# A change to a kernel

A Trainium2 kernel in Tile for eight cores. Each change is traced through the code before it is run; then its result is given, and at the end why.

## The inputs

From the reference program:

~~~python
kernel_name = 'mk_adj_ffn_d1_adj_r2_f2d2fd'
~~~

The reference program's inputs, by name, type and shape, before any split over the cores:

~~~text
x: bfloat16 [10000, 128]
adj: bfloat16 [10000, 10000]
L0_gnn_item_feat: bfloat16 [10000, 128]
L0_gnn_W_item: bfloat16 [128, 128]
L0_gnn_b_item: bfloat16 [128]
L0_gnn_W_user: bfloat16 [128, 128]
L0_gnn_b_user: bfloat16 [128]
L0_ffn_W_ih: bfloat16 [512, 128]
L0_ffn_W_hh: bfloat16 [512, 128]
L0_ffn_b_ih: bfloat16 [512]
L0_ffn_b_hh: bfloat16 [512]
L0_ffn_W_lin: bfloat16 [2, 128]
L0_ffn_b_lin: bfloat16 [2]
L0_ffn_fw_att: bfloat16 [1, 128]
L0_ffn_bw_att: bfloat16 [1, 128]
~~~

## The kernel

This version passes the check below.

~~~python
import numpy as np
import ml_dtypes
import concourse.bass as bass
import concourse.tile as tile
from concourse import mybir
from concourse.expressions_rust import smin
from concourse.replica_groups import get_cc_xor_peer_info
ACT = mybir.ActivationFunctionType
ALU = mybir.AluOpType
BF = mybir.dt.bfloat16
F32 = mybir.dt.float32
U32 = mybir.dt.uint32
L = 20
K = 64
BATCH = [(4, 4)] * 3 + [(2, 2)] * 3 + [(1, 2)] * 2
STARTS = [min(63 * r, 436) for r in range(8)]
FIRST = [0] + [1] * 6 + [63 * 6 + 64 - 436]
TOL = 2.0 ** -6
HB = 8
W = 17
SOFT = 8
GSC = [0.5, 0.5, 1.0, 0.5]
def act(n):
    return 0.055 + 0.00083 * n
def dve(n):
    return 0.07 + 0.00104 * n
def pool(n):
    return 0.12 + 0.0021 * n
class Sched:
    def __init__(self):
        self.free, self.ev, self.res, self.chains = {}, {}, {}, []
        self.end = 0.0
    def add(self, gen, prio, t=0.0):
        c = dict(gen=gen, prio=prio, t=t, eng=None, req=None, dead=False)
        self.chains.append(c)
        self._next(c, None)
    def _next(self, c, val):
        try:
            c["req"] = c["gen"].send(val)
        except StopIteration:
            c["dead"] = True
    def signal(self, key, t=None):
        self.ev[key] = self.end if t is None else t
    def pool(self, name, bufs):
        self.res[name] = dict(bufs=bufs, n=0, rel={})
    def release(self, name, k):
        self.res[name]["rel"][k] = self.end
    def run(self):
        while True:
            self.chains = [c for c in self.chains if not c["dead"]]
            if not self.chains:
                return
            moved = False
            for c in sorted(self.chains, key=lambda c: (-c["prio"], c["t"])):
                while not c["dead"] and c["req"][0] != "op":
                    r = c["req"]
                    if r[0] == "wait":
                        if r[1] not in self.ev:
                            break
                        if self.ev[r[1]] > c["t"]:
                            c["t"], c["eng"] = self.ev[r[1]], None
                        self._next(c, None)
                    else:
                        p = self.res[r[1]]
                        k = p["n"]
                        if k >= p["bufs"] and k - p["bufs"] not in p["rel"]:
                            break
                        if k >= p["bufs"] and p["rel"][k - p["bufs"]] > c["t"]:
                            c["t"], c["eng"] = p["rel"][k - p["bufs"]], None
                        p["n"] += 1
                        self._next(c, (r[2](), k))
                    moved = True
            best = None
            for c in self.chains:
                if c["dead"] or c["req"][0] != "op":
                    continue
                _, eng, cost = c["req"]
                lat = (0.0 if eng == "PE" else 0.127) if c["eng"] == eng else 0.2 if c["eng"] == "PE" else 0.15
                c["s"] = max(c["t"] + lat, self.free.get(eng, 0.0))
                if best is None or c["s"] < best["s"]:
                    best = c
            if best is None:
                if moved:
                    continue
                raise RuntimeError([c["req"][:2] for c in self.chains])
            slack = min(0.3, best["req"][2])
            for c in self.chains:
                if not c["dead"] and c["req"][0] == "op" and c["req"][1] == best["req"][1] and c["prio"] > best["prio"] and c["s"] <= best["s"] + slack:
                    best = c
            _, eng, cost = best["req"]
            self.end = best["s"] + cost
            self.free[eng] = best["t"] = self.end
            best["eng"] = eng
            self._next(best, None)
def op(eng, cost):
    return ("op", eng, cost)
def wait(key):
    return ("wait", key)
def acq(name, make):
    return ("acq", name, make)
def input_shard_spec():
    return {}
def _tables():
    ident = np.eye(128, dtype=np.float32)
    cen = ident - 1.0 / 128
    avg = np.full((128, 128), 1.0 / 128, np.float32)
    core = np.zeros((8, 128), np.float32)
    for r in range(8):
        core[r, 0:8] = (np.arange(8) < r)
        core[r, 8:8 + K] = np.where(np.arange(K) >= FIRST[r], 0.0, -1e30)
    return np.concatenate([ident, cen, avg], 1).astype(ml_dtypes.bfloat16), core
def kernel(tc, ins, outs):
    nc = tc.nc
    out = outs[0]
    V, S, G, PE, SY = nc.vector, nc.scalar, nc.gpsimd, nc.tensor, nc.sync
    sqtab, coretab = _tables()
    t_sq = nc.inline_tensor(sqtab, name="sqtab")
    t_core = nc.inline_tensor(coretab, name="coretab")
    pid = SY.partition_id()
    row0 = SY.snap(smin(pid * 63, 436) * L, min_val=0, max_val=436 * L)
    pidx = SY.snap(pid, min_val=0, max_val=7)
    adjw = ins["adj"][bass.ds(row0, K * L), :]
    from contextlib import ExitStack
    with ExitStack() as es:
        cst = es.enter_context(tc.sbuf_pool(name="cst", bufs=1))
        big = es.enter_context(tc.sbuf_pool(name="big", bufs=1))
        wrk = es.enter_context(tc.sbuf_pool(name="wrk", bufs=2))
        ps_m = es.enter_context(tc.psum_pool(name="ps_m", bufs=2))
        ps_a = es.enter_context(tc.psum_pool(name="ps_a", bufs=2))
        ps_z = es.enter_context(tc.psum_pool(name="ps_z", bufs=2))
        E = mybir.EngineType
        fixed = es.enter_context(ExitStack())
        fixed.enter_context(tc.manual_schedule(engines={E.PE, E.DVE, E.Activation, E.Pool, E.SP}))
        NEWT = V
        pida = G.partition_id()
        pidx2 = G.snap(pida, min_val=0, max_val=7)
        N = L * K
        I32 = mybir.dt.int32
        feat = ins["L0_gnn_item_feat"]
        sq = cst.tile([128, 384], BF, name="sq")
        S.dma_start(out=sq[:], in_=t_sq[:, :])
        wnat = cst.tile([128, 10, 128], BF, name="wnat")
        S.dma_start(out=wnat[:, 0, :], in_=ins["L0_gnn_W_item"][:, :])
        xr = cst.tile([128, 10, 128], BF, name="xr")
        SY.dma_start(out=xr[:], in_=ins["x"][bass.ds(row0, K * L), :].rearrange("(p j) d -> p j d", j=10))
        bi = cst.tile([128, 128], BF, name="bi")
        S.dma_start(out=bi[:], in_=ins["L0_gnn_b_item"][:].partition_broadcast(128))
        Fr = big.tile([128, 40, 256], BF, name="Fr")
        for h in range(4):
            for q in range(4):
                a, b = 10 * h, min(10 * h + 10, 39)
                SY.dma_start(out=Fr[32 * q:32 * q + 32, a:b, :],
                             in_=feat[2500 * q + 64 * a:2500 * q + 64 * b, :].rearrange("(c j s) d -> j c (s d)", j=32, s=2))
        G.memset(Fr[:, 39, :], 0.0)
        for q in range(4):
            G.dma_start(out=Fr[32 * q:32 * q + 2, 39, :],
                        in_=feat[2500 * q + 2496:2500 * q + 2500, :].rearrange("(j s) d -> j (s d)", s=2))
        bu8 = cst.tile([128, 1], BF, name="bu8")
        G.dma_start(out=bu8[:], in_=ins["L0_gnn_b_user"][:].unsqueeze(1))
        zero = cst.tile([128, 512], BF, name="zero")
        V.memset(zero[:], 0.0)
        bcol = cst.tile([128, 8], BF, name="bcol")
        G.dma_start(out=bcol[:, 0:4], in_=ins["L0_ffn_b_ih"][:].rearrange("(j p) -> p j", j=4))
        G.dma_start(out=bcol[:, 4:8], in_=ins["L0_ffn_b_hh"][:].rearrange("(j p) -> p j", j=4))
        late = cst.tile([128, 8], BF, name="late")
        G.dma_start(out=late[:, 0:2], in_=ins["L0_ffn_W_lin"][:, :].rearrange("l h -> h l"))
        G.dma_start(out=late[:, 2:3], in_=ins["L0_ffn_fw_att"][:, :].rearrange("o h -> h o"))
        G.dma_start(out=late[:, 3:4], in_=ins["L0_ffn_bw_att"][:, :].rearrange("o h -> h o"))
        G.dma_start(out=late[:, 4:6], in_=ins["L0_ffn_b_lin"][:].partition_broadcast(128))
        pieces = []
        t0 = 0
        for b, (tb, nf) in enumerate(BATCH):
            nb = 40 // nf
            for f in range(nf):
                pieces.append(dict(b=b, t0=t0, tb=tb, f=f, last=f == nf - 1, blk0=f * nb, nb=nb,
                                   f0=64 * nb * f, f1=min(64 * nb * (f + 1), 2500), w=64 * nb))
            t0 += tb
        def load(p):
            w, tb = p["w"], p["tb"]
            raw = p["raw"]
            rv = raw[:, 0:tb * 2 * w].rearrange("p (t g f) -> p t g f", t=tb, g=2)
            n = p["f1"] - p["f0"]
            if n < w:
                G.memset(rv[:, :, :, n:w], 0.0)
            for q in range(4):
                src = adjw[:, 2500 * q + p["f0"]:2500 * q + p["f1"]].rearrange("(g k t) f -> k t g f", g=2, t=L)
                if tb == 1:
                    SY.dma_start(out=rv[32 * q:32 * q + 32, 0, :, 0:n], in_=src[:, p["t0"]])
                else:
                    for g in range(2):
                        SY.dma_start(out=rv[32 * q:32 * q + 32, :, g, 0:n], in_=src[:, p["t0"]:p["t0"] + tb, g])
        SY.dma_start(out=wnat[:, 1, :], in_=ins["L0_gnn_W_user"][:, :])
        SY.dma_start(out=wnat[:, 2:6, :], in_=ins["L0_ffn_W_ih"][:, :].rearrange("(j p) d -> p j d", p=128))
        SY.dma_start(out=wnat[:, 6:10, :], in_=ins["L0_ffn_W_hh"][:, :].rearrange("(j p) d -> p j d", p=128))
        core = cst.tile([128, 8], F32, name="core")
        G.dma_start(out=core[:], in_=t_core[bass.ds(pidx2, 1), 0:8].squeeze(0).partition_broadcast(128))
        maskf = cst.tile([128, K], F32, name="maskf")
        G.dma_start(out=maskf[:], in_=t_core[bass.ds(pidx2, 1), 8:8 + K].squeeze(0).partition_broadcast(128))
        idb, cen, avg = sq[:, 0:128], sq[:, 128:256], sq[:, 256:384]
        bi4 = cst.tile([128, 512], BF, name="bi4")
        for j in range(4):
            S.copy(bi4[:, 128 * j:128 * j + 128], bi[:])
        idft = cst.tile([128, 128], F32, name="idf")
        G.tensor_copy(idft[:], idb)
        idf = idft[:]
        onf = cst.tile([128, 128], F32, name="onf")
        V.memset(onf[:], 1.0)
        hE = cst.tile([128, K + 1], BF, name="hE")
        V.memset(hE[:], 0.0)
        CE = cst.tile([128, K + 1], F32, name="CE")
        V.memset(CE[:], 0.0)
        wl = cst.tile([128, 2, 128], BF, name="wl")
        V.memset(wl[:], 1.0)
        G1 = [cst.tile([128, 4 * K], F32, name=f"gp{i}") for i in range(2)]
        V.memset(G1[0][:, 3 * K:4 * K], 0.0)
        wT = cst.tile([128, 10, 128], BF, name="wT")
        sd = Sched()
        for nm, b in (("m", 2), ("acc", 2), ("zA", 2), ("zB", 2), ("ft", 3), ("raw", 4), ("rawl", 2), ("tr", 3), ("w", 1)):
            sd.pool(nm, b)
        psm = lambda n, dt=F32: acq("m", lambda: ps_m.tile([128, n], dt, name="m"))
        zt = lambda nm, n: acq(nm, lambda: ps_z.tile([128, n], F32, name=nm))
        for h in range(4):
            sd.signal(("F", h), 13.2 + 2.0 * h)
        hS = big.tile([128, 80, 128], BF, name="hS")
        xT = cst.tile([128, N], BF, name="xT")
        xhu = cst.tile([128, N], BF, name="xhu")
        fts = {}
        def weight(j):
            p, k = yield psm(128, BF)
            yield op("PE", 0.07)
            PE.transpose(p[:], wsub[:, j - 2, :] if 2 <= j < 6 else wnat[:, j, :], idb)
            yield op("Activation", 0.17)
            S.activation(wT[:, j, :], p[:], ACT.Copy, scale=1.0 if j < 2 else GSC[j - 2] if j < 6 else 0.5 * GSC[j - 6])
            sd.release("m", k)
            sd.signal(("w", j))
        def featT(par):
            for c4 in range(par, 20, 2):
                yield wait(("F", c4 // 5))
                ft, kf = yield acq("ft", lambda: wrk.tile([128, 512], BF, name="ft", bufs=3))
                nm = "acc" if par else "m"
                p, k = yield acq(nm, lambda: (ps_a if par else ps_m).tile([128, 512], BF, name=nm))
                yield op("PE", 0.27)
                for j in range(4):
                    bl = c4 * 4 + j
                    PE.transpose(p[:, 128 * j:128 * j + 128], Fr[:, bl // 2, 128 * (bl % 2):128 * (bl % 2) + 128], idb)
                if c4 >= HB and c4 % 4 == 3:
                    yield op("DVE", 0.331)
                    V.tensor_copy(ft[:], p[:])
                else:
                    yield op("Activation", 0.478)
                    S.copy(ft[:], p[:])
                sd.release(nm, k)
                fts[c4] = ft, kf
                sd.signal(("ft", c4))
        def featM(par):
            nm = "zB" if par else "zA"
            yield wait(("w", 0))
            for c4 in range(par, 20, 2):
                yield wait(("ft", c4))
                ft, kf = fts[c4]
                hp, k = yield zt(nm, 512)
                late_ = c4 >= HB
                yield op("PE", 0.54 if late_ else 0.27)
                if late_:
                    PE.matmul(hp[:], avg, bi4[:], start=True, stop=False)
                for j in range(4):
                    PE.matmul(hp[:, 128 * j:128 * j + 128], ft[:, 128 * j:128 * j + 128], wT[:, 0, :], start=not late_, stop=(j == 3 or not late_))
                sd.release("ft", kf)
                o = hS[:, 4 * c4:4 * c4 + 4, :].rearrange("p a d -> p (a d)")
                if late_:
                    yield op("Activation", 0.478)
                    S.copy(o, hp[:])
                else:
                    yield op("DVE", 0.6)
                    V.tensor_tensor(o, hp[:], bi4[:], ALU.add)
                sd.release(nm, k)
                sd.signal(("h", c4))
        vt = cst.tile([128, 4, 10], F32, name="vt")
        mean = cst.tile([128, 10], F32, name="mean")
        xc_ = cst.tile([128, 10, 128], BF, name="xc_")
        x2_ = cst.tile([128, 10, 128], BF, name="x2_")
        wide = lambda a: a.unsqueeze(2).broadcast_to([128, 10, 128])
        def newton(v, y, a, c, cost):
            yield op("DVE", cost)
            V.tensor_scalar(y.bitcast(I32), v.bitcast(I32), -0.5, float(0x5f3759df), ALU.mult, ALU.add)
            for _ in range(2):
                yield op("DVE", cost)
                V.tensor_tensor(a, y, y, ALU.mult)
                yield op("DVE", cost)
                V.scalar_tensor_tensor(c, v, -0.5, a, ALU.mult, ALU.mult)
                yield op("DVE", cost)
                V.scalar_tensor_tensor(y, c, 1.5, y, ALU.add, ALU.mult)
        def stats():
            yield op("DVE", 1.4)
            V.reduce_sum(mean[:], xr[:], axis=mybir.AxisListType.X)
            yield op("DVE", 0.08)
            V.tensor_scalar(mean[:], mean[:], 1.0 / 128, None, ALU.mult)
            yield op("Pool", 2.8)
            G.tensor_tensor(xc_[:], xr[:], wide(mean[:]), ALU.subtract)
            yield op("Pool", 2.8)
            G.tensor_tensor(x2_[:], xc_[:], xc_[:], ALU.mult)
            yield op("DVE", 1.4)
            V.reduce_sum(vt[:, 0, :], x2_[:], axis=mybir.AxisListType.X)
            yield op("DVE", 0.08)
            V.tensor_scalar(vt[:, 0, :], vt[:, 0, :], 1.0 / 128, 1e-5, ALU.mult, ALU.add)
            yield from newton(*(vt[:, i, :] for i in range(4)), 0.08)
            yield op("Pool", 2.8)
            G.tensor_tensor(xc_[:], xc_[:], wide(vt[:, 1, :]), ALU.mult)
            sd.signal("xc")
        def users(src, dst, key):
            for j0 in range(0, 10, 4):
                n = min(4, 10 - j0)
                p, k = yield psm(512, BF)
                yield op("PE", 0.07 * n)
                for j in range(n):
                    PE.transpose(p[:, 128 * j:128 * j + 128], src[:, j0 + j, :], idb)
                for u in range(2):
                    yield op("Activation", act(64 * n))
                    c = K * (10 * u + j0)
                    S.copy(dst[:, c:c + K * n].rearrange("p (j k) -> p j k", k=K),
                           p[:, 0:128 * n].rearrange("p (j k u) -> p u j k", u=2, k=K)[:, u])
                sd.release("m", k)
            sd.signal(key)
        def user_rows():
            yield from users(xr, xT, "xT")
            yield wait("xc")
            yield from users(xc_, xhu, "xhu")
        latef = cst.tile([128, 8], F32, name="latef")
        cc_ = cst.tile([128, 8], F32, name="cc_")
        wsub = cst.tile([128, 4, 128], BF, name="wsub")
        bu = cst.tile([128, 1], F32, name="bu")
        mask = cst.tile([128, K], BF, name="mask")
        dfw = cst.tile([128, 128], BF, name="dfw")
        dinc = cst.tile([128, 128], BF, name="dinc")
        coef = cst.tile([128, 8], F32, name="coef")
        def consts():
            yield op("Pool", 1.3)
            G.tensor_tensor(wsub[:], wnat[:, 2:6, :], wnat[:, 2:6, 127:128].broadcast_to([128, 4, 128]), ALU.subtract)
            yield op("Pool", 0.13)
            G.tensor_tensor(wsub[:, :, 127:128], bcol[:, 0:4].unsqueeze(2), bcol[:, 4:8].unsqueeze(2), ALU.add)
            for j in range(1, 10):
                yield from weight(j)
            sd.signal("w")
            yield op("Pool", 0.1)
            G.tensor_copy(bu[:], bu8[:])
            sd.signal("ind")
            yield op("Pool", 0.2)
            G.tensor_copy(mask[:], maskf[:])
            yield op("Pool", 0.1)
            G.tensor_copy(latef[:, 0:6], late[:, 0:6])
            for o, a, sc in ((0, (4, 5), 2.0), (1, (2, 3), 0.5)):
                yield op("DVE", 0.1)
                V.tensor_scalar(cc_[:, o:o + 1], latef[:, a[0]:a[0] + 1], latef[:, a[1]:a[1] + 1], sc, ALU.subtract, ALU.mult)
            yield op("DVE", 0.1)
            V.tensor_scalar(cc_[:, 2:3], latef[:, 3:4], 0.5, None, ALU.mult)
            yield op("DVE", 0.1)
            V.tensor_scalar(cc_[:, 3:4], latef[:, 2:3], -0.5, None, ALU.mult)
            for i in range(2):
                yield op("DVE", 0.2)
                V.tensor_scalar(wl[:, i, :], wl[:, i, :], latef[:, i:i + 1], [-1.0, 1.0][i], ALU.mult, ALU.mult)
            yield op("DVE", 0.2)
            V.tensor_scalar(dfw[:], idf, cc_[:, 3:4], None, ALU.mult)
            yield op("DVE", 0.2)
            V.tensor_scalar(dinc[:], idf, cc_[:, 1:2], None, ALU.mult)
            yield op("DVE", 0.2)
            V.tensor_scalar(coef[:], core[:], cc_[:, 1:2], cc_[:, 2:3], ALU.mult, ALU.add)
            sd.signal("consts")
        X1p = cst.tile([128, 10, K, 2], BF, name="X1p")
        Hb = cst.tile([128, 10, K, 2], BF, name="Hb")
        W2 = cst.tile([128, 10, K, 2], BF, name="W2")
        In = cst.tile([128, 10, K, 2], BF, name="In")
        tots = cst.tile([128, L], F32, name="tots")
        pre = cst.tile([128, 2], F32, name="pre")
        V.memset(pre[:], 0.0)
        V.memset(tots[:], 0.0)
        late_sum = [cst.tile([128, K], F32, name=f"late_sum{i}") for i in range(L - W)]
        lead = cst.tile([128, K, 2], BF, name="lead")
        G.memset(lead[:], 0.0)
        inr = [cst.tile([128, K], F32, name=f"inr{i}") for i in range(2)]
        def at(tl, t, a=0, b=K):
            return tl[:, t % 10, a:b, t // 10]
        xh = cst.tile([128, N], BF, name="xh")
        G.memset(xh[:], 1.0)
        GA = [cst.tile([128, 128], F32, name=f"ga{i}") for i in range(2)]
        GB = [cst.tile([128, 128], F32, name=f"gb{i}") for i in range(2)]
        hp1 = [cst.tile([128, K], BF, name=f"hp1_{i}") for i in range(2)]
        accs = {}
        def loads():
            T = 22.1
            for i, p in enumerate(pieces):
                nm = "rawl" if p["last"] else "raw"
                p["raw"], p["rk"] = yield acq(nm, lambda: big.tile([128, 5120], BF, name=nm, bufs=2 if p["last"] else 4))
                yield op("SP", 0.0)
                load(p)
                T = max(T, sd.end) + p["tb"] * 64 * 4 * (p["f1"] - p["f0"]) * 2 / 332e3
                sd.signal(("raw", i), T + 1.8)
        def turns():
            unit = 640
            for i, p in enumerate(pieces):
                yield wait(("raw", i))
                p["tr"], p["tk"] = yield acq("tr", lambda: wrk.tile([128, 5120], BF, name="tr", bufs=3))
                for u in range(p["tb"] * p["w"] // unit):
                    yield op("DVE", 0.735)
                    V.transpose(p["tr"][:, 2 * unit * u:2 * unit * (u + 1)].bitcast(U32),
                                p["raw"][:, 2 * unit * u:2 * unit * (u + 1)].bitcast(U32))
                sd.release("rawl" if p["last"] else "raw", p["rk"])
                sd.signal(("tr", i))
        def mms():
            for i, p in enumerate(pieces):
                n = K * p["tb"]
                yield wait(("tr", i))
                if p["f"] == 0:
                    acc, ka = yield acq("acc", lambda: ps_a.tile([128, 256], F32, name="acc"))
                    accs[p["b"]] = acc, ka
                acc, ka = accs[p["b"]]
                tr = p["tr"][:, 0:p["tb"] * 2 * p["w"]].rearrange("p (g f) -> p g f", f=p["w"])
                for c in range(p["nb"]):
                    bl = p["blk0"] + c
                    if i < 4:
                        yield wait(("h", bl // 2))
                    for s in range(2):
                        yield op("PE", 0.131 * n / 256 + 0.004)
                        mv = tr[:, :, 64 * c:64 * c + 64].rearrange("p g (i s) -> p g i s", s=2)[:, :, :, s]
                        PE.matmul(acc[:, 0:n], hS[:, 2 * bl + s, :], mv, start=(p["f"] == 0 and c == 0 and s == 0), stop=False)
                sd.release("tr", p["tk"])
                if p["last"]:
                    yield wait("xhu")
                    yield wait(("w", 1))
                    yield op("PE", 0.131 * n / 256)
                    PE.matmul(acc[:, 0:n], wT[:, 1, :], xhu[:, K * p["t0"]:K * p["t0"] + n], start=False, stop=True)
                    sd.signal(("acc", p["b"]))
        def newton_pool(hv, y, a, m):
            cols = [slice(i, i + 1) for i in range(m)]
            yield op("Pool", 0.15)
            G.tensor_scalar(y.bitcast(I32), hv.bitcast(I32), -0.5, float(0x5f3759df - 2 ** 30 - 2 ** 22), ALU.mult, ALU.add)
            for _ in range(2):
                yield op("Pool", 0.15 * m)
                for c in cols:
                    G.tensor_scalar(a[:, c], y[:, c], y[:, c], hv[:, c], ALU.mult, ALU.mult)
                yield op("Pool", 0.15 * m)
                for c in cols:
                    G.tensor_scalar(y[:, c], a[:, c], 1.5, y[:, c], ALU.add, ALU.mult)
        eps = cst.tile([128, 1], F32, name="eps")
        V.memset(eps[:], -0.5e-5)
        def finish(b):
            tb = BATCH[b][0]
            t0 = sum(x[0] for x in BATCH[:b])
            n = K * tb
            cols = slice(K * t0, K * t0 + n)
            sz = f"{n}"
            yield wait("ind")
            yield wait(("acc", b))
            acc, ka = accs[b]
            rl = wrk.tile([128, n], BF, name="rl" + sz)
            yield op("Activation", act(n))
            S.activation(rl[:], acc[:, 0:n], ACT.Relu, bias=bu[:])
            sd.release("acc", ka)
            sd.add(keep(rl, t0, tb), 1, sd.end)
            xc, k = yield psm(n)
            yield op("PE", 0.131 * n / 128)
            PE.matmul(xc[:], cen, xT[:, cols], start=True, stop=False)
            PE.matmul(xc[:], cen, rl[:], start=False, stop=True)
            s2 = wrk.tile([128, n], BF, name="s2" + sz)
            yield op("Activation", act(n))
            S.activation(s2[:], xc[:], ACT.Square)
            xs = wrk.tile([128, n], F32, name="xs" + sz)
            def centered(k):
                yield op("Activation", act(n))
                S.copy(xs[:], xc[:])
                sd.release("m", k)
                sd.signal(("xs", b))
            sd.add(centered(k), 6, sd.end)
            if n <= 64:
                va, k = yield psm(n)
                yield op("PE", 0.05)
                PE.matmul(va[:], avg, s2[:], start=True, stop=True)
                nt = wrk.tile([128, 4, n], F32, name="ntw")
                v, y, a, c = (nt[:, i, :] for i in range(4))
                yield op("DVE", dve(n))
                V.tensor_scalar(v, va[:], 1e-5, None, ALU.add)
                sd.release("m", k)
                yield from newton(v, y, a, c, dve(n))
                yield wait(("xs", b))
                yield op("DVE", dve(n))
                V.tensor_tensor(xh[0:127, cols], xs[0:127, :], y[0:127, :], ALU.mult)
            else:
                m = n // 128
                va, k = yield psm(m)
                yield op("PE", 0.07 * m)
                for i in range(m):
                    PE.matmul(va[:, i:i + 1], s2[:, 128 * i:128 * i + 128], avg[:, 0:1], start=True, stop=True)
                nt = wrk.tile([128, 3, m], F32, name="nt" + sz)
                hv, y, a = (nt[:, i, :] for i in range(3))
                yield op("Activation", 0.15)
                S.activation(hv, va[:], ACT.Identity, bias=eps[:], scale=-0.5)
                sd.release("m", k)
                yield from newton_pool(hv, y, a, m)
                yb = wrk.tile([128, 2, m], BF, name="yb" + sz)
                yield op("Pool", 0.15)
                G.tensor_copy(yb[:, 0, :], y)
                yield op("Pool", 0.18)
                G.tensor_tensor(yb[:, 1, :], y, yb[:, 0, :], ALU.subtract)
                rs, k = yield psm(n)
                yield op("PE", 0.131 * m)
                for i in range(m):
                    for h in range(2):
                        PE.matmul(rs[:, 128 * i:128 * i + 128], yb[:, h, i:i + 1].broadcast_to([128, 128]), idb, start=(h == 0), stop=(h == 1))
                yield wait(("xs", b))
                yield op("DVE", dve(n))
                V.tensor_tensor(xh[0:127, cols], xs[0:127, :], rs[0:127, :], ALU.mult)
                sd.release("m", k)
            for t in range(t0, t0 + tb):
                sd.signal(("xh", t))
        def keep(rl, t0, tb):
            for t in range(t0, t0 + tb):
                yield op("Pool", 0.27)
                G.tensor_tensor(at(X1p, t), rl[:, K * (t - t0):K * (t - t0) + K], xT[:, K * t:K * t + K], ALU.add)
        zs = {}
        def zpre(ps, nm, o, n):
            yield wait("ind")
            yield wait("w")
            for t in {1: range(W), 2: range(W), 3: range(W, L)}[ps]:
                yield wait(("xh", t))
                if ps == 2:
                    yield wait("p1")
                z, k = yield zt(nm, 4 * n)
                zs[ps, nm, t] = z, k
                for j in range(4):
                    yield op("PE", 0.03 * n / 32)
                    PE.matmul(z[:, j * n:(j + 1) * n], wT[:, 2 + j, :], xh[:, K * t + o:K * t + o + n], start=(j == 0), stop=False, skip_group_check=True)
                sd.signal(("z", ps, nm, t))
        def step(ps, nm, t, n, hprev, g, gn_c, hout):
            yield wait(("z", ps, nm, t))
            z, k = zs[ps, nm, t]
            if hprev is not None:
                yield op("PE", 0.12 * n / 32)
                for j in range(4):
                    PE.matmul(z[:, j * n:(j + 1) * n], wT[:, 6 + j, :], hprev, start=False, stop=(j == 3), skip_group_check=True)
            yield op("Activation", act(3 * n))
            S.activation(g[:, 0:3 * n], z[:, 0:3 * n], ACT.Tanh)
            tend = sd.end
            to = wrk.tile([128, n], F32, name="to" + nm)
            yield op("Activation", act(n))
            S.activation(to[:], z[:, 3 * n:4 * n], ACT.Tanh)
            sd.release(nm, k)
            P = wrk.tile([128, 2 * n], F32, name="P" + nm)
            yield op("DVE", dve(2 * n))
            V.scalar_tensor_tensor(P[:], g[:, 0:2 * n], 1.0, g[:, 2 * n:4 * n], ALU.add, ALU.mult)
            yield op("DVE", dve(n))
            V.scalar_tensor_tensor(gn_c, P[:, n:2 * n], 0.5, P[:, 0:n], ALU.mult, ALU.add)
            sd.signal(("c", ps, nm, t))
            tcn = wrk.tile([128, n], F32, name="tc" + nm)
            yield op("Activation", act(n) + 0.03)
            S.activation(tcn[:], gn_c, ACT.Tanh, scale=0.5)
            yield op("DVE", dve(n))
            V.scalar_tensor_tensor(hout, to[:], 1.0, tcn[:], ALU.add, ALU.mult)
        onb = cst.tile([128, 128], BF, name="onb")
        V.memset(onb[:], 1.0)
        one = cst.tile([128, 1], F32, name="one")
        V.memset(one[:], 1.0)
        half = cst.tile([128, 1], F32, name="half")
        V.memset(half[:], 0.5)
        def soft_step(t, hprev, g, gn_c, hout):
            yield wait(("z", 1, "zA", t))
            z, k = zs[1, "zA", t]
            if hprev is not None:
                yield op("PE", 0.2)
                for j in range(4):
                    PE.matmul(z[:, j * K:(j + 1) * K], wT[:, 6 + j, :], hprev, start=False, stop=(j == 3), skip_group_check=True)
            yield op("Activation", act(192))
            S.activation(g[:, 0:3 * K], z[:, 0:3 * K], ACT.Tanh)
            to = wrk.tile([128, K], F32, name="tozA")
            yield op("Activation", 0.11)
            S.activation(g[:, 0:K], g[:, 0:K], ACT.Identity, bias=one[:])
            yield op("Activation", 0.11)
            S.activation(g[:, K:2 * K], g[:, K:2 * K], ACT.Identity, bias=half[:], scale=half[:])
            yield op("Activation", 0.11)
            S.activation(to[:], z[:, 3 * K:4 * K], ACT.Tanh)
            sd.release("zA", k)
            P = wrk.tile([128, 2 * K], F32, name="PzA")
            yield op("Pool", 0.33)
            G.tensor_tensor(P[:], g[:, 0:2 * K], g[:, 2 * K:4 * K], ALU.mult)
            yield op("Pool", 0.26)
            G.tensor_tensor(gn_c, P[:, 0:K], P[:, K:2 * K], ALU.add)
            tcn = wrk.tile([128, K], F32, name="tczA")
            yield op("Activation", 0.14)
            S.activation(tcn[:], gn_c, ACT.Tanh, scale=0.5)
            yield op("Activation", 0.11)
            S.activation(to[:], to[:], ACT.Identity, bias=one[:])
            yield op("Pool", 0.26)
            G.tensor_tensor(hout, to[:], tcn[:], ALU.mult)
        def pass1():
            for t in range(W):
                hprev = None if t == 0 else hp1[(t + 1) % 2][:]
                cn = G1[(t + 1) % 2][:, 3 * K:4 * K]
                if t < SOFT:
                    yield from soft_step(t, hprev, G1[t % 2], cn, hp1[t % 2][:])
                else:
                    yield from step(1, "zA", t, K, hprev, G1[t % 2], cn, hp1[t % 2][:])
            sd.add(save(cn), 8, sd.end)
            for o, GX in ((0, GA), (32, GB)):
                yield op("DVE", 0.1)
                V.tensor_copy(GX[W % 2][:, 96:128], cn[:, o:o + 32])
            sd.signal("half")
        def pass1_half(nm, GX, o):
            yield wait("half")
            for t in range(W, L):
                hprev = hp1[(W - 1) % 2][:, o:o + 32] if t == W else at(Hb, t - 1, o, o + 32)
                cn = GX[(t + 1) % 2][:, 96:128] if t < L - 1 else CE[:, 1 + o:33 + o]
                ho = at(Hb, t, o, o + 32) if t < L - 1 else hE[:, 1 + o:33 + o]
                yield from step(3, nm, t, 32, hprev, GX[t % 2], cn, ho)
                sd.signal(("h1", nm, t))
        def join():
            yield wait(("h1", "zA", L - 1))
            yield wait(("h1", "zB", L - 1))
            sd.signal("p1")
            yield op("DVE", 0.1)
            V.tensor_copy(GA[0][:, 96:128], CE[:, 0:32])
            yield op("DVE", 0.1)
            V.tensor_copy(GB[0][:, 96:128], CE[:, 32:64])
            sd.signal("p2")
        CF = cst.tile([128, K], F32, name="CF")
        CW = cst.tile([128, K], F32, name="CW")
        def save(c):
            yield op("Pool", 0.26)
            G.tensor_copy(CW[:], c)
        def pass2(nm, GX, o):
            yield wait("p2")
            for t in range(W):
                hprev = hE[:, o:o + 32] if t == 0 else at(Hb, t - 1, o, o + 32)
                gn = GX[(t + 1) % 2][:, 96:128] if t < W - 1 else CF[:, o:o + 32]
                yield from step(2, nm, t, 32, hprev, GX[t % 2], gn, at(Hb, t, o, o + 32))
                sd.signal(("H", nm, t))
        halves = []
        def gate(t, total):
            if not halves:
                halves.append((yield acq("acc", lambda: ps_a.tile([128, 2 * K], F32, name="acc")))[0])
            d = halves[0][:, K * (t % 2):K * (t % 2) + K]
            yield op("PE", 0.15)
            PE.matmul(d, avg, mask[:], start=True, stop=False)
            PE.matmul(d, wl[:, 1, :], at(Hb, t), start=False, stop=False)
            PE.matmul(d, wl[:, 0, :], at(Hb, t), start=False, stop=True)
            sd.signal(("gate", t))
            if t < W - 1:
                yield wait(("c", 2, "zA", t + 1))
                yield wait(("c", 2, "zB", t + 1))
            yield op("DVE", 0.2)
            V.scalar_tensor_tensor(at(W2, t), d, cc_[:, 0:1], at(Hb, t), ALU.is_gt, ALU.mult, accum_out=total)
        def gates():
            yield wait("consts")
            for t in range(W, L):
                yield wait(("h1", "zA", t))
                yield wait(("h1", "zB", t))
                if t == L - 1:
                    yield op("Pool", 0.2)
                    G.tensor_copy(at(Hb, t), hE[:, 1:K + 1])
                yield from gate(t, tots[:, t:t + 1])
                s = late_sum[t - W]
                yield op("Pool", 0.26)
                if t == W:
                    G.tensor_copy(s[:], at(W2, t))
                else:
                    G.tensor_tensor(s[:], late_sum[t - W - 1][:], at(W2, t), ALU.add)
                yield op("Pool", 0.2)
                G.tensor_copy(at(In, t), s[:])
                sd.signal(("In", t))
            for t in range(W):
                yield wait(("H", "zA", t))
                yield wait(("H", "zB", t))
                yield from gate(t, tots[:, t:t + 1] if t < W - 1 else pre[:, 1:2])
                if t == 0:
                    yield op("Pool", 0.2)
                    G.tensor_copy(inr[0][:], at(W2, 0))
                elif t < W - 1:
                    yield op("Pool", 0.26)
                    G.tensor_tensor(inr[t % 2][:], inr[(t + 1) % 2][:], at(W2, t), ALU.add)
                else:
                    yield op("DVE", 0.14)
                    V.tensor_tensor(inr[t % 2][:], inr[(t + 1) % 2][:], at(W2, t), ALU.add)
                sd.signal(("inr", t))
                if t < W - 1:
                    yield op("Pool", 0.2)
                    G.tensor_copy(at(In, t), inr[t % 2][:])
                else:
                    yield op("Activation", 0.11)
                    S.copy(at(In, t), inr[t % 2][:])
                    yield op("Activation", 0.11)
                    S.copy(lead[:, :, 1], inr[t % 2][:])
                    sd.signal("lead")
                sd.signal(("In", t))
                if t == W - 2:
                    yield op("DVE", 0.09)
                    V.reduce_sum(pre[:, 0:1], tots[:], axis=mybir.AxisListType.X)
        GROUPS = [(0, 4), (4, 4), (8, 2)]
        pos = [None] * 3
        sc = cst.tile([128, K], F32, name="sc")
        V.memset(sc[:, 0:1], 0.0)
        pr = lambda tl: tl.rearrange("p k u -> p (k u)")
        def rows():
            yield wait("consts")
            last = W - 11
            for j in list(range(last + 1, 10)) + list(range(last + 1)):
                g = next(i for i, (j0, n) in enumerate(GROUPS) if j0 <= j < j0 + n)
                j0, n = GROUPS[g]
                if last - 1 <= j <= last:
                    yield wait(("gate", W - 1))
                if j <= last:
                    yield wait(("In", 10 + j))
                else:
                    yield wait(("In", j))
                    yield wait(("In", 10 + j))
                first = pos[g] is None
                if first:
                    if j0 < 8:
                        po, _ = yield psm(512)
                    else:
                        po, _ = yield acq("acc", lambda: ps_a.tile([128, 256], F32, name="acc"))
                    pos[g] = po
                o = pos[g][:, 128 * (j - j0):128 * (j - j0) + 128]
                for src, w in ((X1p, idb), (Hb, idb), (W2, dfw[:]), (In, dinc[:])):
                    yield op("PE", 0.07)
                    PE.matmul(o, pr(src[:, j]), w, start=first and src is X1p, stop=False, skip_group_check=True)
            yield wait("lead")
            for j in range(last + 1, 10):
                g = next(i for i, (j0, n) in enumerate(GROUPS) if j0 <= j < j0 + n)
                o = pos[g][:, 128 * (j - GROUPS[g][0]):128 * (j - GROUPS[g][0]) + 128]
                yield op("PE", 0.07)
                PE.matmul(o, pr(lead[:]), dinc[:], start=False, stop=False, skip_group_check=True)
        def totals():
            yield wait(("inr", W - 1))
            last = inr[(W - 1) % 2]
            yield op("DVE", 0.18)
            V.tensor_tensor_scan(sc[:, 1:K], last[:, 0:K - 1], late_sum[-1][:, 0:K - 1], 0.0, ALU.add, ALU.add)
        def serial(far):
            xa = lambda r, h: far[h][:, r, :].rearrange("p (t k) -> p t k", k=K)
            x1a = lambda r, h: far[2 + h][:, r, :].rearrange("p (j k u) -> p j k u", k=K, u=2)
            bases = [wrk.tile([128, 2, 10, K, 2], F32, name=f"base{i}", tag="tr", bufs=3) for i in range(3)]
            bases.append(big.tile([128, 2, 10, K, 2], F32, name="base3", tag="rawl", bufs=2))
            h = wrk.tile([128, 1], BF, name="sh", bufs=1)
            V.memset(h[:], 0.0)
            g = wrk.tile([128, 4], F32, name="sg", bufs=1)
            V.memset(g[:], 0.0)
            run = wrk.tile([128, 1], F32, name="srun", bufs=1)
            V.memset(run[:], 0.0)
            for r in range(8):
                base = bases[r // 2][:, r % 2]
                with tc.For_i(FIRST[r], K, 1) as k:
                    xc = wrk.tile([128, L], BF, name="sxc", bufs=1)
                    x1c = wrk.tile([128, L], BF, name="sx1c", bufs=1)
                    for i in range(2):
                        V.tensor_copy(xc[:, 10 * i:10 * i + 10], xa(r, i)[:, :, bass.ds(k, 1)].rearrange("p t o -> p (t o)"))
                        V.tensor_copy(x1c[:].rearrange("p (u j) -> p j u", u=2)[:, 5 * i:5 * i + 5, :].unsqueeze(2),
                                      x1a(r, i)[:, :, bass.ds(k, 1), :])
                    z = ps_z.tile([128, 4 * L], F32, name="zA")
                    for j in range(4):
                        PE.matmul(z[:, L * j:L * j + L], wT[:, 2 + j, :], xc[:], start=(j == 0), stop=False, skip_group_check=True)
                    zt_ = z[:].rearrange("p (j t) -> p t j", j=4)
                    hc = wrk.tile([128, L], BF, name="shc", bufs=1)
                    for t in range(L):
                        hp = h[:] if t == 0 else hc[:, t - 1:t]
                        for j in range(4):
                            PE.matmul(z[:, L * j + t:L * j + t + 1], wT[:, 6 + j, :], hp, start=False, stop=(j == 3), skip_group_check=True)
                        S.activation(g[:, 0:3], zt_[:, t, 0:3], ACT.Tanh)
                        so = wrk.tile([128, 1], F32, name="so", bufs=1)
                        S.activation(so[:], zt_[:, t, 3:4], ACT.Tanh)
                        sp = wrk.tile([128, 2], F32, name="sp", bufs=1)
                        V.scalar_tensor_tensor(sp[:], g[:, 0:2], 1.0, g[:, 2:4], ALU.add, ALU.mult)
                        V.scalar_tensor_tensor(g[:, 3:4], sp[:, 1:2], 0.5, sp[:, 0:1], ALU.mult, ALU.add)
                        stc = wrk.tile([128, 1], F32, name="stc", bufs=1)
                        S.activation(stc[:], g[:, 3:4], ACT.Tanh, scale=0.5)
                        V.scalar_tensor_tensor(hc[:, t:t + 1], so[:], 1.0, stc[:], ALU.add, ALU.mult)
                    V.tensor_copy(h[:], hc[:, L - 1:L])
                    d = ps_a.tile([128, L], F32, name="acc")
                    PE.matmul(d[:], wl[:, 1, :], hc[:], start=True, stop=False)
                    PE.matmul(d[:], wl[:, 0, :], hc[:], start=False, stop=True)
                    w2 = wrk.tile([128, L], F32, name="sw2", bufs=1)
                    V.scalar_tensor_tensor(w2[:], d[:], cc_[:, 0:1], hc[:], ALU.is_gt, ALU.mult)
                    inc = wrk.tile([128, L], F32, name="sinc", bufs=1)
                    V.tensor_tensor_scan(inc[:], w2[:], w2[:], run[:], ALU.add, ALU.bypass)
                    V.tensor_copy(run[:], inc[:, L - 1:L])
                    b = wrk.tile([128, L], F32, name="sb", bufs=1)
                    V.scalar_tensor_tensor(b[:], w2[:], cc_[:, 3:4], hc[:], ALU.mult, ALU.add)
                    V.scalar_tensor_tensor(b[:], inc[:], cc_[:, 1:2], b[:], ALU.mult, ALU.add)
                    V.tensor_tensor(b[:], b[:], x1c[:], ALU.add)
                    V.tensor_copy(base[:, :, bass.ds(k, 1), :], b[:].rearrange("p (u j) -> p j u", u=2).unsqueeze(2))
            V.tensor_tensor(run[:], run[:], cc_[:, 2:3], ALU.mult)
            for r in range(8):
                base = bases[r // 2][:, r % 2]
                F = FIRST[r]
                V.tensor_scalar(base[:, :, F:K, :], base[:, :, F:K, :], run[:], None, ALU.add)
                for j in range(10):
                    p = ps_m.tile([128, 128], F32, name="m")
                    PE.matmul(p[0:128 - 2 * F, :], base[:, j, F:K, :].rearrange("p k u -> p (k u)"), idf, start=True, stop=True)
                    ob = wrk.tile([128, 128], BF, name="sob")
                    S.copy(ob[0:128 - 2 * F, :], p[0:128 - 2 * F, :])
                    dst = out[(STARTS[r] + F) * L:(STARTS[r] + K) * L, :].rearrange("(p j) d -> p j d", j=10)
                    G.dma_start(out=dst[:, j, :], in_=ob[0:128 - 2 * F, :])
        every = cst.tile([128, 8, 2], F32, name="every")
        oks = cst.tile([128, 8, 2], F32, name="oks")
        ok = cst.tile([128, 2], F32, name="ok")
        V.memset(ok[:], 0.0)
        dd = cst.tile([128, 128], F32, name="dd")
        ces = ExitStack()
        net = {}
        def meet():
            yield wait("p2")
            yield op("Pool", 0.1)
            net["allo"] = big.tile([128, 8, 1280], BF, name="allo", tag="Fr")
            far = [big.tile([128, 8, 640], BF, name=f"far{i}", tag="raw", bufs=4) for i in range(4)]
            net["far"] = far
            cc = ces.enter_context(tc.collective(replica_groups=[list(range(8))], sems=10,
                                                 shared_outs=[every[:], oks[:], net["allo"][:]] + [f[:] for f in far]))
            net["cc"] = cc
            x1f = X1p[:].rearrange("p j k u -> p (j k u)")
            for f, src in zip(far, (xh[:, 0:640], xh[:, 640:1280], x1f[:, 0:640], x1f[:, 640:1280])):
                yield op("Pool", 0.1)
                cc.remote_dma_broadcast_einops(f[:], src, remote_sem=cc.sems[8], repeat="R p f -> S p R f")
            yield op("Pool", 0.1)
            cc.wait_inc(cc.sems[8], 64, acquire=[f[:] for f in far])
        def w0():
            p, k = yield zt("zA", 512)
            yield op("PE", 2.6)
            for _ in range(6):
                PE.matmul(p[:], zero[:, 0:128], zero[:], start=True, stop=True)
            sd.release("zA", k)
            yield from weight(0)
        sd.add(w0(), 5, 10.0)
        sd.add(stats(), 3, 13.0)
        sd.add(loads(), 9, 9.0)
        for par in range(2):
            sd.add(featT(par), 4, 13.0)
            sd.add(featM(par), 4, 13.0)
        sd.add(user_rows(), 2, 14.0)
        sd.add(consts(), 2, 21.0)
        sd.add(turns(), 1)
        sd.add(mms(), 1)
        for b in range(len(BATCH)):
            sd.add(finish(b), 7)
        sd.add(zpre(1, "zA", 0, K), 6)
        sd.add(pass1(), 8)
        for nm, GX, o in (("zA", GA, 0), ("zB", GB, 32)):
            sd.add(zpre(3, nm, o, 32), 6)
            sd.add(pass1_half(nm, GX, o), 8)
        sd.add(join(), 8)
        sd.add(zpre(2, "zA", 0, 32), 5)
        sd.add(zpre(2, "zB", 32, 32), 5)
        sd.add(pass2("zA", GA, 0), 8)
        sd.add(pass2("zB", GB, 32), 8)
        sd.add(gates(), 4)
        sd.add(rows(), 2)
        sd.add(totals(), 7)
        sd.add(meet(), 1)
        sd.run()
        cc, allo = net["cc"], net["allo"]
        cc.remote_dma_broadcast_einops(every[:], pre[:], remote_sem=cc.sems[7], repeat="R p f -> S p R f")
        cc.wait_inc(cc.sems[7], 16, acquire=[every[:]])
        V.tensor_tensor(dd[:, K:2 * K], CF[:], CW[:], ALU.subtract)
        V.tensor_tensor(dd[:, 0:K], at(Hb, W - 1), hp1[(W - 1) % 2][:], ALU.subtract)
        V.scalar_tensor_tensor(dd[:], dd[:], 1.0, dd[:], ALU.mult, ALU.mult)
        mk = cst.tile([128, 8, 2], F32, name="mk")
        st = cst.tile([128, 1], F32, name="st")
        V.scalar_tensor_tensor(mk[:], every[:], 1.0, coef[:].unsqueeze(2).broadcast_to([128, 8, 2]), ALU.mult, ALU.mult, accum_out=st[:])
        hi = cst.tile([128, K, 2], BF, name="hi")
        two = lambda a: a.unsqueeze(2).broadcast_to([128, K, 2])
        V.tensor_scalar(hi[:], two(sc[:]), cc_[:, 1:2], st[:], ALU.mult, ALU.add)
        V.scalar_tensor_tensor(dd[:], dd[:], TOL * TOL, onf[:], ALU.is_le, ALU.mult, accum_out=ok[:, 0:1])
        osb = cst.tile([128, 10, 128], BF, name="osb")
        for g, (_, n) in enumerate(GROUPS):
            PE.matmul(pos[g][:, 0:128 * n], pr(hi[:]), idb.unsqueeze(1).broadcast_to([128, n, 128]), start=False, stop=True, skip_group_check=True)
        for g, eng in ((0, S.copy), (1, V.tensor_copy), (2, S.copy)):
            j0, n = GROUPS[g]
            eng(osb[:, j0:j0 + n, :].rearrange("p j d -> p (j d)"), pos[g][:, 0:128 * n])
        PARTS = [(0, 10)]
        cc.remote_dma_broadcast_einops(oks[:], ok[:], remote_sem=cc.sems[9], repeat="R p f -> S p R f")
        cc.wait_inc(cc.sems[9], 16, acquire=[oks[:]])
        for arm in tc.SwitchCoreId([E.Pool], n=128):
            r = arm.logical % 8
            if r:
                to = get_cc_xor_peer_info(arm.logical, r)
                for a, b in PARTS:
                    cc.remote_dma(allo[:, r, 128 * a:128 * b], osb[:, a:b, :].rearrange("p a d -> p (a d)"), remote_sem=cc.sems[r - 1],
                                  pid=to.peer_pid, routing_id=to.peer_routing_id, dma_engine_mask=to.peer_dma_mask)
            else:
                cc.wait_entry_barrier(synchronizes=[])
                for q in range(1, 8):
                    n = bin(get_cc_xor_peer_info(arm.logical + q, q).peer_dma_mask).count("1")
                    cc.wait_inc(cc.sems[q - 1], len(PARTS) * n, acquire=[allo[:, q, :]])
        V.scalar_tensor_tensor(mk[:, :, 0], oks[:, :, 0], 127.5, onf[:, 0:8], ALU.is_ge, ALU.mult, accum_out=st[:])
        al = ps_m.tile([1, 1], F32, name="m")
        PE.matmul(al[:], st[:], onf[:, 0:1], start=True, stop=True)
        r0 = cst.tile([1, 1], F32, name="r0")
        V.tensor_scalar(r0[:], core[0:1, 0:1], -1.0, 1.0, ALU.mult, ALU.add)
        bad = cst.tile([1, 1], I32, name="bad")
        V.tensor_scalar(bad[:], al[:], 1023.5, r0[:], ALU.is_lt, ALU.mult)
        ces.close()
        with tc.If(pid == 0):
            for r in (0, 1, 2, 4, 5, 6, 3, 7):
                dst = out[STARTS[r] * L:(STARTS[r] + K) * L, :].rearrange("(p j) d -> p (j d)", j=10)
                src = allo[:, r, :] if r else osb[:].rearrange("p a d -> p (a d)")
                for a, b in [(0, 10)] if r else PARTS:
                    SY.dma_start(out=dst[2 * FIRST[r]:128, 128 * a:128 * b], in_=src[2 * FIRST[r]:128, 128 * a:128 * b])
        redo = nc.values_load(bad[0:1, 0:1], min_val=0, max_val=1)
        fixed.close()
        with tc.If(redo != 0):
            serial(net["far"])
~~~

## The check

Each version is built for the chip and then run in the instruction-level simulator with its race detector on. The run must end, and the outputs must be finite and agree with the reference within bounds. A version can fail by a data race, a semaphore race, a deadlock, NaN or inf, wrong values, a read of memory that it has not written, or a refusal by the build. The simulator fills memory that was never written with NaN and refuses most reads of bytes that still belong to an earlier tile. Tile gives a tile its slot at its first write; tiles of one tag take their slots in the order in which the code first writes them, while other ready work may be reordered; a deadlock over slots is found when the kernel is built. The race detector takes semaphore waits and drains, with what follows from them, as order. Queue order serves between TensorE's matmuls and transposes, except in the row-tile case below; on another engine it does not order a compute instruction's write after an earlier compute instruction's read, whatever the distance. It also counts as data races, when nothing orders them, two engines on one PSUM bank and 32-partition quadrant, reads included; two matmuls from different row tiles of one tiling mode into one bank and quadrant; and two Pool instructions in which different Q7 cores both read or both write the same 16 partitions, the cores being counted from each operand's start partition. A wait on an engine's compute instruction covers its earlier compute instructions. Most reads of SBUF or PSUM bytes last written under another tensor's name are refused, padding included.

## Change 1, to the kernel above

~~~diff
--- before.py
+++ after.py
@@ -440,6 +440,13 @@
                 yield op("Pool", 0.15 * m)
                 for c in cols:
                     G.tensor_scalar(y[:, c], a[:, c], 1.5, y[:, c], ALU.add, ALU.mult)
+        onb = cst.tile([128, 128], BF, name="onb")
+        V.memset(onb[:], 1.0)
+        epb = cst.tile([128, K], BF, name="epb")
+        ehi = float(ml_dtypes.bfloat16(1e-5))
+        V.memset(epb[:], 0.0)
+        V.memset(epb[0:1, :], ehi)
+        V.memset(epb[32:33, :], 1e-5 - ehi)
         eps = cst.tile([128, 1], F32, name="eps")
         V.memset(eps[:], -0.5e-5)
         def finish(b):
@@ -472,17 +479,30 @@
             sd.add(centered(k), 6, sd.end)
             if n <= 64:
                 va, k = yield psm(n)
-                yield op("PE", 0.05)
-                PE.matmul(va[:], avg, s2[:], start=True, stop=True)
+                yield op("PE", 0.08)
+                PE.matmul(va[:], onb[:], epb[:], start=True, stop=False)
+                PE.matmul(va[:], avg, s2[:], start=False, stop=True)
                 nt = wrk.tile([128, 4, n], F32, name="ntw")
-                v, y, a, c = (nt[:, i, :] for i in range(4))
+                y, u, a, w = (nt[:, i, :] for i in range(4))
                 yield op("DVE", dve(n))
-                V.tensor_scalar(v, va[:], 1e-5, None, ALU.add)
+                V.tensor_scalar(y.bitcast(I32), va[:].bitcast(I32), -0.5, float(0x5f3759df), ALU.mult, ALU.add)
+                def scaled():
+                    yield wait(("xs", b))
+                    yield op("DVE", dve(n))
+                    V.scalar_tensor_tensor(w, xs[:], -0.3125, y, ALU.mult, ALU.mult)
+                    sd.signal(("xy", b))
+                sd.add(scaled(), 6, sd.end)
+                yield op("DVE", dve(n))
+                V.tensor_tensor(a, y, y, ALU.mult)
+                yield op("DVE", dve(n))
+                V.tensor_tensor(u, va[:], a, ALU.mult)
                 sd.release("m", k)
-                yield from newton(v, y, a, c, dve(n))
-                yield wait(("xs", b))
+                for c in (-4.2, 7.0):
+                    yield op("DVE", dve(n))
+                    V.scalar_tensor_tensor(a, u if c < 0 else a, c, u, ALU.add, ALU.mult)
+                yield wait(("xy", b))
                 yield op("DVE", dve(n))
-                V.tensor_tensor(xh[0:127, cols], xs[0:127, :], y[0:127, :], ALU.mult)
+                V.scalar_tensor_tensor(xh[0:127, cols], a[0:127, :], -7.0, w[0:127, :], ALU.add, ALU.mult)
             else:
                 m = n // 128
                 va, k = yield psm(m)
@@ -554,8 +574,6 @@
             S.activation(tcn[:], gn_c, ACT.Tanh, scale=0.5)
             yield op("DVE", dve(n))
             V.scalar_tensor_tensor(hout, to[:], 1.0, tcn[:], ALU.add, ALU.mult)
-        onb = cst.tile([128, 128], BF, name="onb")
-        V.memset(onb[:], 1.0)
         one = cst.tile([128, 1], F32, name="one")
         V.memset(one[:], 1.0)
         half = cst.tile([128, 1], F32, name="half")
~~~

### Trace

1. The diff, hunk by hunk.
   - Hunk 1: `onb` [128,128] BF moves earlier. New `epb` [128,64] BF in `cst` (128 bytes per partition) gets three Vector memsets: all rows, row 0, row 32.
   - Hunk 2: the `n <= 64` branch of `finish`. `va` (tag "m", PSUM) now takes two matmuls. `nt` ("ntw", [128,4,n]) is renamed `y, u, a, w`. `va` is read by two Vector instructions before `sd.release("m", k)`. A new chain `scaled` signals `("xy", b)`. A cubic replaces `newton`, and the last write to `xh[0:127, cols]` becomes a `scalar_tensor_tensor`.
   - Hunk 3: the old `onb` definition goes away.

2. Which batches enter the branch? `BATCH` is three of tb=4, three of tb=2, two of tb=1. n = 64·tb gives 256, 128, 64, so only b=6 and b=7 (t0 = 18 and 19) take it. `epb` has K = 64 columns and n = 64, so `PE.matmul(va[:], onb[:], epb[:], ...)` has shapes [128,128] and [128,64] into [128,64]. That is 256 bytes, inside one bank.

3. Are `onb` and `epb` written before they are read? All their memsets are issued in plain code before `sd.run()`, and the matmuls are issued inside it. `epb[:]` is cleared over all 128 partitions first, so no row is unwritten. The row 0 and row 32 memsets overlap the first one. They are write-after-write on one tile, which the tile access history tracks, and the matmul depends on all three. Start partitions 0 and 32 begin quadrants, and a memset has no inputs, so the two-input quadrant rule does not apply. `onb` has no reader between its old and new place, so moving it loses nothing. No other tile is named `epb`.

4. What does `va` hold? The sum over partitions of 1·epb is ehi + bf16(1e-5 − ehi), and ehi is exactly representable. The second half is a correction of order 1e-8, itself rounded to bf16, so the sum is 1e-5 to far better than needed. The second matmul adds avg·s2, the mean square. The result is the variance plus 1e-5 on every partition, the same quantity that `V.tensor_scalar(v, va[:], 1e-5, None, ALU.add)` used to form.

5. Do the PSUM flags fit? The first matmul has `start=True`, which clears the bits of the bank and overwrites. The second has `start=False, stop=True` over the same 64 columns and 128 partitions, and adds. The Trainium skill's PSUM page says a matmul without `first_mm` accumulates where the bit is set, and all bits in these columns were just set. "m" tiles each own a bank, so no second group opens between the two. Both matmuls follow one `yield`, so nothing is issued between them either.

6. Are the Vector operands legal? `va[:].bitcast(I32)` is a 4-byte PSUM read at an aligned address, and the output `y.bitcast(I32)` is in SBUF. `V.tensor_tensor(u, va[:], a, ALU.mult)` has one PSUM input and one SBUF input, within the limit of one PSUM tensor input. The remaining instructions read SBUF only, starting at partition 0. The bitcast keeps the tensor's name.

7. Is the cubic right? With u = v·y², the loop gives a = (u − 4.2)·u, then a = (a + 7)·u, that is u³ − 4.2u² + 7u. The last instruction forms (a − 7)·w with w = −0.3125·xs·y. Multiplied out: xs·y·(2.1875 − 2.1875u + 1.3125u² − 0.3125u³). The series of 1/√u in e = 1 − u to third order is 1 + e/2 + 3e²/8 + 5e³/16. Its constant is 2.1875, its u coefficient −0.5 − 0.75 − 0.9375 = −2.1875, its u² coefficient 0.375 + 0.9375 = 1.3125, and its u³ coefficient −0.3125. All four agree. The magic start is off by up to about 3.5 percent, so |e| is near 0.07 and the remainder is about 0.27·e⁴, near 7e-6. That is below bf16 rounding in `xh`. The variance is at least about 1e-5, so no infinity arises.

8. In-place and aliasing: could the second loop trip spoil its own input? It reads `a` and `u` and writes `a` with identical patterns, element by element. `w` is index 3 and is touched by no one but `scaled` and the final instruction. The generator binds `c` only as the loop value, and no closure uses it. `scaled` captures `w`, `y`, `xs`, `b`, `n`, none of which is reassigned in that branch.

9. Can `("xy", b)` never be signalled? `scaled` waits for `("xs", b)`, which `centered` signals after `S.copy(xs[:], xc[:])`. `centered` was added earlier and waits for nothing. `scaled` is added after the instruction writing `y` has been issued, so its read follows the write. The final instruction is issued only after `wait(("xy", b))`, so `w` has its writer ahead of it. `xs` is written over all 128 partitions, so the full-height read in `scaled` finds data.

10. Does the longer hold on `va` tangle the two "m" slots? Inside b=6 the tiles are xc then va. `centered` frees xc without help from va. va is freed after two further Vector instructions (square and product), neither of which waits for a key. For b=7, xc and va need those same releases, which all come. `rows` takes "m" permanently only after `("In", 7)` and the gates of pass 2, well after t = 19 was normalised. The release follows the last read of `va` in the code, and the next writer of that slot waits for both reads. "ntw" and "xs64" have two slots each and exactly two tiles each.

11. The removed `newton` call here takes only its own chain of Vector dependencies with it; `stats` still uses the function. Writes to `xh[0:127, cols]` leave row 127 at the 1.0 from `G.memset(xh[:], 1.0)`, as before, and `("xh", t)` is still signalled after the write. Space grows by `epb` alone, 128 bytes before padding.

12. Weighing: no step left a fault open. The riskiest new access is the second read of `va` by the product into `u`, closed by `sd.release("m", k)` standing after it together with the dependency on all accessors. Next is `w`, closed by `yield wait(("xy", b))`. Some risk remains in the shifted schedule and in the integer view of PSUM, neither of which any printed line turns into a failure. The forecast is a pass.

Verdict before the run: it passes the check (chance of passing: 87 in 100).

### Result

The version passed the check.

## Why change 1 passed

A near version read memory that it had not written, or went out of bounds:

~~~text
concourse.bass_interp.WorkerFailure: Worker process crashed during simulation: 1 (exit code 1), 2 (exit code 1), 3 (exit code 1), 4 (exit code 1), 5 (exit code 1), 6 (exit code 1), 7 (exit code 1), 8 (exit code 1)
Worker 1 raised RuntimeError: Attempt to read data for sbuf tensor ntw_2039 (id: 217) accessed memory that's uninitialized
(The other workers' errors are in this exception's `raised`, and on stderr.)
~~~

From that version to this one:

~~~diff
--- before.py
+++ after.py
@@ -491,5 +491,5 @@
                     yield op("DVE", dve(n))
                     V.scalar_tensor_tensor(w, xs[:], -0.3125, y, ALU.mult, ALU.mult)
-                    sd.signal(("w", b))
+                    sd.signal(("xy", b))
                 sd.add(scaled(), 6, sd.end)
                 yield op("DVE", dve(n))
@@ -501,5 +501,5 @@
                     yield op("DVE", dve(n))
                     V.scalar_tensor_tensor(a, u if c < 0 else a, c, u, ALU.add, ALU.mult)
-                yield wait(("w", b))
+                yield wait(("xy", b))
                 yield op("DVE", dve(n))
                 V.scalar_tensor_tensor(xh[0:127, cols], a[0:127, :], -7.0, w[0:127, :], ALU.add, ALU.mult)
~~~

The easiest place to break is the read of `w` in `V.scalar_tensor_tensor(xh[0:127, cols], a[0:127, :], -7.0, w[0:127, :], ALU.add, ALU.mult)`. `w` is written by the separate chain `scaled`, and only the scheduler's key decides that it is issued first. The rule is in the code: `run` lets a wait through when `r[1]` is in `self.ev`, whoever signalled it.

The passing version waits on `("xy", b)`, and the only signal of that key is the one after the write of `w`.

The near version used `("w", b)`. `weight` does `sd.signal(("w", j))` for j = 0 to 9, and this branch runs for b = 6 and 7, so both keys are taken. `consts` runs weights 1 to 9 before `sd.signal("ind")`, and `finish` begins with `yield wait("ind")`. The wait was therefore met before `scaled` ran at all, and the final read could be issued ahead of the write.

The message names `ntw_2039` as uninitialized. `y`, `u` and `a` are written earlier in `finish`'s own chain, each over all its columns and partitions, so the only quarter that can still be unwritten is `w`. Tile derives dependencies from the traced order, so a later write cannot protect an earlier read.

The cubic itself expands correctly: 2.1875, −2.1875, 1.3125, −0.3125.

On a chip. No chip run of this version is shown, and a pass in the simulator leaves that open.

The trace in hindsight. The forecast was right. Step 9 decided it: the final instruction follows `wait(("xy", b))`, so `w` is written first. Step 9 asked whether the key could be missing, but not whether another chain could signal it early, which is how the near version fell; the printed signals show that no other chain uses "xy". Recounted and holding: only b = 6 and 7, t0 18 and 19, take the branch; `epb` adds 128 bytes per partition; the four coefficients and a remainder near 7e-6 agree. The run settles step 12's doubts for the simulator: the shifted schedule and the integer view of PSUM.

To carry over. When a chain added to this kernel's scheduler hands data over by a key, list every `sd.signal` whose key can take the same name and number: `("w", b)` with b = 6 or 7 was already met by `weight`.
